# A change to a kernel

A Trainium2 kernel in raw Bass. Each change is traced through the code before it is run; then its result is given, and at the end why.

## The inputs

The reference program's inputs, by name, type and shape:

~~~text
x: float32 [8, 512, 512]
ctx_768: float32 [8, 77, 384]
L0_xattn_ln1_w: float32 [512]
L0_xattn_ln1_b: float32 [512]
L0_xattn_ln2_w: float32 [384]
L0_xattn_ln2_b: float32 [384]
L0_xattn_ln3_w: float32 [512]
L0_xattn_ln3_b: float32 [512]
L0_xattn_Wq: float32 [512, 512]
L0_xattn_Wkv: float32 [384, 1024]
L0_xattn_Wproj: float32 [512, 512]
L0_xattn_bproj: float32 [512]
L0_xattn_W1: float32 [512, 2048]
L0_xattn_b1: float32 [2048]
L0_xattn_W2: float32 [2048, 512]
L0_xattn_b2: float32 [512]
L1_xattn_ln1_g: float32 [512]
L1_xattn_ln1_b: float32 [512]
L1_xattn_ln2_g: float32 [512]
L1_xattn_ln2_b: float32 [512]
L1_xattn_ln3_g: float32 [512]
L1_xattn_ln3_b: float32 [512]
L1_xattn_sa_wq: float32 [512, 512]
L1_xattn_sa_bq: float32 [512]
L1_xattn_sa_wk: float32 [512, 512]
L1_xattn_sa_bk: float32 [512]
L1_xattn_sa_wv: float32 [512, 512]
L1_xattn_sa_bv: float32 [512]
L1_xattn_sa_wo: float32 [512, 512]
L1_xattn_sa_bo: float32 [512]
L1_xattn_ca_wq: float32 [512, 512]
L1_xattn_ca_bq: float32 [512]
L1_xattn_ca_wk: float32 [512, 384]
L1_xattn_ca_bk: float32 [512]
L1_xattn_ca_wv: float32 [512, 384]
L1_xattn_ca_bv: float32 [512]
L1_xattn_ca_wo: float32 [512, 512]
L1_xattn_ca_bo: float32 [512]
L1_xattn_mlp_w1: float32 [2048, 512]
L1_xattn_mlp_b1: float32 [2048]
L1_xattn_mlp_w2: float32 [512, 2048]
L1_xattn_mlp_b2: float32 [512]
~~~

## The kernel

This version passes the check below. Parts that the changes do not touch are left out, as marked.

~~~python
from contextlib import ExitStack
import numpy as np
import concourse.bass as bass
from concourse import mybir
F32 = mybir.dt.float32
F32R = mybir.dt.float32r
ACT = mybir.ActivationFunctionType
ALU = mybir.AluOpType
AX = mybir.AxisListType
P = 128
B, S, D = 8, 512, 512
L, CTX = 77, 384
H, HD = 16, 32
HID = 4 * D
KT = D // P
CT = CTX // P
TT = S // P
G = H // 4
# ... lines 19 to 22 left out
COLS = [("L0_ln1_w", D), ("L0_ln1_b", D), ("L0_ln2_w", CTX), ("L0_ln2_b", CTX), ("L0_ln3_w", D), ("L0_ln3_b", D),
        ("L0_b1", HID), ("L1_ln1_g", D), ("L1_ln1_b", D), ("L1_ln2_g", D), ("L1_ln2_b", D), ("L1_ln3_g", D),
        ("L1_ln3_b", D), ("L1_sa_bq", D), ("L1_sa_bk", D), ("L1_sa_bv", D), ("L1_ca_bq", D), ("L1_ca_bk", D),
        ("L1_ca_bv", D), ("L1_mlp_b1", HID)]
# ... lines 27 to 31 left out
    def __init__(self, sem, per, unit=1, skip=0, batches=None, start=0):
        self.sem, self.per, self.unit, self.skip, self.start = sem, per, unit, skip, start
        self.end = start + ((B if batches is None else batches) * per - skip) * unit
    def at(self, b, k):
        return self.start + (b * self.per + k + 1 - self.skip) * self.unit
    def no(self, i):
        return self.start + (i + 1) * self.unit
# ... lines 39 to 51 left out
    def sb(self, name, shape, dt=F32):
        if self.spots is not None:
            return self.nc.alloc_sbuf_tensor_at(f"{self.name}_{name}", shape, dt, offset=self.base + self.spots[name])
        return self.ctx.enter_context(self.nc.sbuf_tensor(f"{self.name}_{name}", shape, dt))
# ... lines 56 to 79 left out
def add_lo(nc, lo, hi, bank, bias):
    if bias is None:
        return nc.vector.tensor_tensor(lo, bank, f32(hi), ALU.subtract)
    return nc.vector.scalar_tensor_tensor(lo, bank, bias, f32(hi), ALU.add, ALU.subtract)
def diagonal(ap):
    return bass.AP(ap.tensor, ap.offset, [list(ap.ap[0]), [P + HD, 4], [1, HD]])
def weight_staging(ph, slots, chunks, parts=1):
    wt = Names()
    wt.slots = slots
    wt.ns = len(slots)
    wt.chunks = []
    wt.full = [ph.events(f"w_full{i}", 1, 16 * parts, batches=chunks // len(slots)) for i in range(len(slots))]
    wt.hi = ph.events("w_hi", batches=chunks)
    wt.lo = ph.events("w_lo", batches=chunks)
    return wt
def add_matrix(wt, w, hi, lo, scale=1.0, rows=2):
    v = w.rearrange("(c p) n -> p c n", p=P)
    for c in range(0, v.shape[1], rows):
        wt.chunks.append(([v[:, c:c + rows, :]], flat(hi[:, c:c + rows, :]), flat(lo[:, c:c + rows, :]), scale))
def load_weights(sp, wt, first, end):
    for i in range(first, end):
        if i >= wt.ns:
            sp.wait_ge(wt.lo.sem, wt.lo.at(i - wt.ns, 0))
        at = 0
# ... lines 104 to 113 left out
def weight_lo(nc, wt, i):
    _, hi, lo, scale = wt.chunks[i]
    return nc.vector.scalar_tensor_tensor(lo, wt.slots[i % wt.ns][:, 0:hi.shape[1]], scale, f32(hi),
                                          ALU.mult, ALU.subtract)
def token_buffers(ph, w, b, temps=2, residual=None, made=0, batches=B, hT=None, stores=B):
# ... lines 119 to 122 left out
    x.xs = ph.sb("xs", [P, TT, D])
    x.bias = ph.sb("bias", [P, D])
# ... lines 125 to 131 left out
    x.xr = x.xs if residual is None else residual
    loads = 2 if residual is None else 1
    x.full = [ph.events(f"xs_full{t}", loads, 16, made, batches) for t in range(TT)]
    x.stored = [ph.events(f"stored{t}", 1, 16, 0, stores) for t in range(TT)]
    x.bias_in = ph.events("bias_in", 1, 16, 0, 1)
    x.e_power = ph.events("power_set", batches=1)
    x.e_st = ph.events("ln_st", TT, 1, made * TT, batches)
# ... lines 139 to 142 left out
    x.e_tr = ph.events("ln_tr", KT, 1, made * KT, batches)
# ... lines 144 to 151 left out
def ln_stats(nc, x, t, xs=None):
    return nc.vector.bn_stats(x.stats[:, t, :], (x.xs if xs is None else xs)[:, t, :])
# ... lines 154 to 161 left out
def ln_normalise(nc, x, t, xs=None):
    xs = x.xs if xs is None else xs
    return nc.vector.tensor_scalar(xs[:, t, :], xs[:, t, :], x.mv[:, t, 0:1], x.rs[:, t:t + 1],
                                   ALU.subtract, ALU.mult)
def ln_transpose(nc, x, bank, c, ident, xs=None):
    xs = x.xs if xs is None else xs
    for t in range(TT):
        last = nc.tensor.transpose(bank[:, t * P:(t + 1) * P], xs[:, t, c * P:(c + 1) * P], ident)
# ... lines 170 to 183 left out
def feed_forward(nc, ph, block, cst, ca, x_in, x_out, ln_w, ln_b, w1, b1, w2, b2_row, emit=None):
# ... lines 185 to 187 left out
    x = token_buffers(ph, ln_w, ln_b, made=1, hT=ca.hT, stores=B if emit is None else 0)
    x_old, x_new = token_tiles(x_in), token_tiles(x_out)
    wt = weight_staging(ph, [ph.sb(f"stage{i}", [P, 2 * S]) for i in range(2)], JT, parts=2)
# ... lines 191 to 203 left out
    if emit is not None:
        h_new, xb_new = token_tiles(emit.h), token_tiles(emit.x)
        rows, hn = wt.slots[0].rearrange("p (a n) -> p a n", a=2), wt.slots[1].rearrange("p (a n) -> p a n", a=2)
        plus, xp, hn2 = ph.sb("plus", [P, D]), ph.sb("xp", [P, 2, D]), ph.sb("hn2", [P, 2, D])
# ... lines 208 to 215 left out
    def F1(pe, b, par, j):
        if b == 0:
            pe.wait_ge(wt.lo.sem, wt.lo.at(j, 0))
        if b == 0 and j == 0:
            pe.wait_ge(ca.x.e_hl.sem, ca.x.e_hl.at(B, KT - 1))
            pe.wait_ge(ca.e_ex.sem, ca.e_ex.at(B - 1, ca.TILES - 1))
# ... lines 222 to 246 left out
    def weights_hi(act, i):
        if i == 0:
            act.wait_ge(ca.e_q.sem, ca.e_q.at(B - 1, G - 1))
        if i == EARLY:
            act.wait_ge(ca.e_pv.sem, ca.e_pv.at(B - 1, CA_STEPS - 1))
        if i == FF_OVER_OUTPUT:
            act.wait_ge(ca.e_out.sem, ca.e_out.at(B - 1, TT - 1))
        act.wait_ge(wt.full[i % wt.ns].sem, wt.full[i % wt.ns].at(i // wt.ns, 0))
        weight_hi(nc, wt, i).then_inc(wt.hi.sem, wt.hi.unit)
    def lo(dve, b, j):
# ... lines 257 to 259 left out
    def weights_lo(dve, i):
        dve.wait_ge(wt.hi.sem, wt.hi.at(i, 0))
        weight_lo(nc, wt, i).then_inc(wt.lo.sem, wt.lo.unit)
    def first_weights(sp):
        sp.wait_ge(ca.x.e_tr.sem, ca.x.e_tr.at(B, KT - 1))
# ... lines 265 to 281 left out
    def h_stats(dve, b):
        for t in range(TT):
            dve.wait_ge(x.e_res.sem, x.e_res.at(b, t))
            nc.vector.bn_stats(stats2[:, t, :], x.xs[:, t, :]).then_inc(e_st2.sem, e_st2.unit)
# ... lines 286 to 288 left out
    def h_norm(dve, b, t):
        if t == 0:
            dve.wait_ge(e_rs2.sem, e_rs2.no(b))
        if b == 0 and t < 2:
            dve.wait_ge(wt.lo.sem, wt.lo.at(JT - 1, 0))
        if b * TT + t >= 2 and not apart(b, t):
            dve.wait_ge(h_stored[t % 2].sem, h_stored[t % 2].no((b * TT + t) // 2 - 1))
        nc.vector.tensor_scalar(hn_tile(b, t), x.xs[:, t, :], mv2[:, t, 0:1], rs2[:, t:t + 1],
                                ALU.subtract, ALU.mult).then_inc(e_hn.sem, e_hn.unit)
    def biased(pool, b, t):
# ... lines 299 to 301 left out
        nc.gpsimd.tensor_tensor(xp[:, t % 2, :], x.xs[:, t, :], plus[:, :], ALU.add)\
# ... lines 303 to 313 left out
    def main(sa=None):
        @block.sync
        def _(sp):
            def pro():
                sp.wait_ge(ca.x.e_xb.sem, ca.x.e_xb.at(B - 1, TT - 1))
                sp.dma_start(x.bias[:, :], b2_row.partition_broadcast(P)).then_inc(x.bias_in.sem, x.bias_in.unit)
            def body(b, par, last):
                if not last:
                    if b == 0:
                        sp.wait_ge(ca.x.e_tr.sem, ca.x.e_tr.at(B, KT - 1))
                        for t in range(TT):
                            sp.wait_ge(ca.x.stored[t].sem, ca.x.stored[t].at(B - 1, 0))
                    for t in range(TT):
                        if emit is not None and b > 0:
                            break
                        if b > 0:
                            sp.wait_ge(x.stored[t].sem, x.stored[t].at(b - 1, 0))
                        sp.dma_start(x.xs[:, t, :], x_old[b + 1, t]).then_inc(x.full[t].sem, x.full[t].unit)
                if emit is not None and b > 0:
                    for t in range(TT):
                        store_xb(sp, b - 1, t)
                    for t in range(TT):
                        store_h(sp, b - 1, t)
                        if exists(b + 1):
                            sp.dma_start(x.xs[:, t, :], x_old[b + 1, t]).then_inc(x.full[t].sem, x.full[t].unit)
                if b == 0:
                    load_weights(sp, wt, FIRST, JT)
                    if emit is not None:
                        sp.wait_ge(wt.lo.sem, wt.lo.at(JT - 1, 0))
# ... lines 343 to 348 left out
                sp.wait_ge(x.e_tr.sem, x.e_tr.at(b if last else b + 1, KT - 1))
                for t in range(TT):
                    sp.dma_start(x.xs[:, t, :], x_old[b, t]).then_inc(x.full[t].sem, x.full[t].unit)
                for t in range(TT):
# ... lines 353 to 355 left out
                    sp.dma_start(x_new[b, t], x.xs[:, t, :]).then_inc(x.stored[t].sem, x.stored[t].unit)
# ... lines 357 to 361 left out
            else:
                for t in range(TT):
                    sp.wait_ge(x.stored[t].sem, x.stored[t].at(B - 1, 0))
        @block.tensor
        def _(pe):
            def T(n, c):
                if n == 1 and c == 0:
                    pe.wait_ge(ca.x.e_res.sem, ca.x.e_res.at(B - 1, TT - 1))
# ... lines 370 to 372 left out
                ln_transpose(nc, x, T_bank[c % 2], c, cst.ident[:, :]).then_inc(x.e_tr.sem, x.e_tr.unit)
# ... lines 374 to 400 left out
        def _(act):
            def whole(n, c):
                act.wait_ge(x.e_tr.sem, x.e_tr.at(n, c))
# ... lines 404 to 426 left out
        def _(dve):
            def stat(n, t):
                dve.wait_ge(x.full[t].sem, x.full[t].at(n, 0 if n == 0 else -1))
                ln_stats(nc, x, t).then_inc(x.e_st.sem, x.e_st.unit)
            def aggregate(n):
                for t in range(TT):
                    dve.wait_ge(x.e_st.sem, x.e_st.at(n, t))
                    ln_mean(nc, x, t).then_inc(x.e_mv.sem, x.e_mv.unit)
            def normalise(n):
                dve.wait_ge(x.e_rs.sem, x.e_rs.at(n, 0))
                for t in range(TT):
                    ln_normalise(nc, x, t).then_inc(x.e_xn.sem, x.e_xn.unit)
# ... lines 439 to 443 left out
            def body(b, par, last):
                for j in range(1, JT):
                    if b == 0 and j + 1 < JT:
                        weights_lo(dve, j + 1)
                    lo(dve, b, j)
# ... lines 449 to 454 left out
                    if not last:
                        if AT - 7 <= j < AT - 3:
                            stat(b + 1, j - (AT - 7))
                        if j == AT - 3:
                            aggregate(b + 1)
                        if j == AT - 2:
                            normalise(b + 1)
# ... lines 462 to 467 left out
                if not last:
                    lo(dve, b + 1, 0)
# ... lines 470 to 514 left out
    early.F1, early.lo = F1, lo
# ... lines 516 to 536 left out
def self_attention(nc, ph, block, cst, ff, h_in, x_biased, x_out, wq, bq, wk, bk, wv, bv, wo):
    W = {n: (ph.sb(f"{n}h", [P, KT, D], F32R), ph.sb(f"{n}l", [P, KT, D], F32R)) for n in ("wq", "wk", "wv", "wo")}
# ... lines 539 to 541 left out
    V = ph.sb("V", [P, TT, 2, D], F32R)
# ... lines 543 to 553 left out
    oTh, oTl = ph.sb("oTh", [P, G, S], F32R), ph.sb("oTl", [P, G, S], F32R)
    hs, rx, rx_last = (ph.sb(n, [P, 2, D]) for n in ("hs", "rx", "rx_last"))
    hTh, hTl = ph.sb("hTh", [P, KT, S], F32R), ph.sb("hTl", [P, KT, S], F32R)
    h_old, x_res, x_new = token_tiles(h_in), token_tiles(x_biased), token_tiles(x_out)
    wt = weight_staging(ph, [ph.sb(f"raw{i}", [P, 2 * D]) for i in range(8)], 8)
# ... lines 559 to 583 left out
    no = {u: i for i, u in enumerate(units)}
# ... lines 585 to 596 left out
    stored = [ph.events(f"stored{i}", 1, 16) for i in range(2)]
    e_tr, e_hh, e_hl = ph.events("h_tr", TT), ph.events("hh", TT), ph.events("hl", TT)
# ... lines 599 to 608 left out
    e_st, e_ex = ph.events("st"), ph.events("ex")
    e_eh = {e: ph.events(f"eh_{e}") for e in ("act", "pool")}
    e_el = {e: ph.events(f"el_{e}") for e in ("dve", "pool")}
    e_pvh, e_pv = ph.events("pv_half"), ph.events("pv")
# ... lines 613 to 630 left out
    def load(sp, b, t):
        if b == B - 1 and t == 0:
            ff.emitted(sp, B - 1)
        if b * TT + t >= 2:
            sp.wait_ge(e_tr.sem, e_tr.no(b * TT + t - 2))
        sp.dma_start(hs[:, t % 2, :], h_old[b, t]).then_inc(hs_full[t % 2].sem, 16)
# ... lines 637 to 644 left out
    def h_transposed(pe, b, t):
# ... lines 646 to 657 left out
        last.then_inc(e_tr.sem, e_tr.unit)
    def h_hi(act, b, t):
        act.wait_ge(e_tr.sem, e_tr.at(b, t))
# ... lines 661 to 670 left out
    def weights_lo(dve, i):
# ... lines 672 to 674 left out
        weight_lo(nc, wt, i).then_inc(wt.lo.sem, wt.lo.unit)
# ... lines 676 to 679 left out
    def loads(sp):
        ff.emitted(sp, 0)
        sp.wait_ge(ff.x.e_hl.sem, ff.x.e_hl.at(B - 1, KT - 1))
        for t in range(2):
            load(sp, 0, t)
        weight_chunks(sp, 0, QK_CHUNKS)
        for t in range(2, TT):
            load(sp, 0, t)
        weight_chunks(sp, QK_CHUNKS, CHUNKS)
    def stacks(sp, n, group, pair):
# ... lines 690 to 692 left out
        if group >= 2:
            sp.wait_ge(e_st.sem, e_st.no(8 * (group - 2) + 4 * pair + 3))
# ... lines 695 to 711 left out
    def o_lo(dve, g):
        dve.wait_ge(e_oh.sem, e_oh.no(g))
        add_lo(nc, oTl[:, g % G, :], oTh[:, g % G, :], onorm[:, :], None).then_inc(e_ol.sem, e_ol.unit)
    def last_products(pe, quarters):
        wh, wl = W["wo"]
        for c in quarters:
# ... lines 718 to 720 left out
            for t in range(TT):
# ... lines 722 to 724 left out
                last = product(nc, last_bank(t), oTh[:, c, ts], oTl[:, c, ts], wh[:, c, :], wl[:, c, :],
# ... lines 726 to 735 left out
    def store(sp, b, t):
        sp.wait_ge(e_res.sem, e_res.at(b, t))
        sp.dma_start(x_new[b, t], residual(b, t)).then_inc(stored[t % 2].sem, 16)
    def load_residual(sp, b, t):
        if (b, t // 2) == (B - 1, 1):
            sp.wait_ge(e_pv.sem, e_pv.no(PAIRS - 1))
        elif b * TT + t >= 2:
            sp.wait_ge(stored[t % 2].sem, stored[t % 2].no((b * TT + t) // 2 - 1))
# ... lines 744 to 750 left out
    def main(ca):
        @block.sync
        def _(sp):
# ... lines 754 to 764 left out
            for t in range(2):
                load(sp, 1, t)
# ... lines 767 to 770 left out
            for b in range(B):
                for n in steps_of(b):
# ... lines 773 to 775 left out
                    if n % 2 == 0 and n >= 2:
                        line_up((n - 2) // 2)
                    for step, kind in ((2 - LEAD_S, "q"), (4 - LEAD_S, "k")):
                        if n == step:
                            for pair in range(2):
                                stacks(sp, kind, 1, pair)
                    for t in range(TT):
                        if n == SA_EMITTED[t] - LEAD_S:
                            ff.store_h(sp, B - 1, t)
                    if n == 1:
                        ff.emitted(sp, B - 1)
                    if b == B - 1 and s == CA_AHEAD.load:
# ... lines 788 to 793 stand in the diff
                        continue
                    for step, kind, ahead, g, pair in ((3, "q", 0, 2, 0), (5, "k", 0, 2, 0), (6, "q", 0, 2, 1),
                                                       (6, "k", 0, 2, 1), (10, "q", 0, 3, 0), (12, "k", 0, 3, 0),
                                                       (14, "q", 0, 3, 1), (14, "k", 0, 3, 1), (19, "q", 1, 0, 0),
                                                       (21, "k", 1, 0, 0), (22, "q", 1, 0, 1), (22, "k", 1, 0, 1),
                                                       (27, "q", 1, 1, 0), (29, "k", 1, 1, 0), (30, "q", 1, 1, 1),
                                                       (30, "k", 1, 1, 1)):
                        if step == s and exists(b + ahead):
                            stacks(sp, kind, (b + ahead) * G + g, pair)
                    if s in (12, 13) and b + 1 < B:
                        load(sp, b + 1, 2 + (12, 13).index(s))
                    if s in (15, 16) and b + 2 < B:
                        load(sp, b + 2, (15, 16).index(s))
# ... lines 807 to 814 left out
        def _(pe):
            def bank_free(u):
                if T_before.get(u):
# ... lines 818 to 820 left out
            def piece(kind, b, i, c):
# ... lines 822 to 837 left out
                else:
                    if b == 0 and i == 0 and c == 0:
                        pe.wait_ge(wt.lo.sem, wt.lo.at(CHUNKS - 1, 0))
# ... lines 841 to 844 left out
                    last = product(nc, bank[:, :], oTh[:, c, ts], oTl[:, c, ts], wh[:, c, :], wl[:, c, :],
# ... lines 846 to 859 left out
            def scores_T(n):
# ... lines 861 to 869 left out
                last.then_inc(e_st.sem, e_st.unit)
# ... lines 871 to 878 left out
            def PV(n, low):
# ... lines 880 to 902 left out
                if low:
                    last.then_inc(e_pv.sem, e_pv.unit)
                else:
                    last.then_inc(e_pvh.sem, e_pvh.unit)
            for kind, i in SA_FIRST:
                if i == 0:
                    pe.wait_ge(wt.lo.sem, wt.lo.no(2 * "qkV".index(kind) + 1))
# ... lines 910 to 912 left out
            for b in range(B):
                for n in steps_of(b):
# ... lines 915 to 936 left out
                    if b == B - 1 and n % STEPS in CA_AHEAD.transposes:
                        if n % STEPS == CA_AHEAD.transposes[0]:
                            evacuated(pe, len(units) - 2)
                            evacuated(pe, len(units) - 1)
                        ca.T(pe, 0, CA_AHEAD.transposes.index(n % STEPS))
            last_products(pe, range(KT - 1))
            ca.first_products(pe)
        @block.scalar
        def _(act):
# ... lines 946 to 952 left out
            def exp(n):
                act.wait_ge(e_st.sem, e_st.no(n))
# ... lines 955 to 958 left out
            def o_out(h):
                act.wait_ge(e_pv.sem, e_pv.no(2 * h + 1))
# ... lines 961 to 991 left out
            for b in range(B):
                for n in steps_of(b):
# ... lines 994 to 1010 left out
                    if b == B - 1 and n % STEPS - 1 in CA_AHEAD.transposes:
                        ca.whole(act, 0, CA_AHEAD.transposes.index(n % STEPS - 1))
                    if b == B - 1 and n % STEPS in CA_AHEAD.weights:
                        ca.weights_hi(act, CA_AHEAD.weights.index(n % STEPS))
            o_out(HEADS - 1)
            ca.first_high(act)
        @block.vector
        def _(dve):
# ... lines 1019 to 1025 left out
            def e_lo(n):
                by = EH_BY[n]
                dve.wait_ge(e_eh[by].sem, e_eh[by].no(kth(EH_BY, n)))
                if n >= 2:
                    dve.wait_ge(e_pv.sem, e_pv.no(n - 2))
# ... lines 1031 to 1056 left out
            for b in range(B):
                for n in steps_of(b):
# ... lines 1059 to 1084 left out
                    if b == B - 1 and s in CA_AHEAD.stats:
                        ca.statistics(dve, CA_AHEAD.stats.index(s))
                    if b == B - 1 and s in CA_AHEAD.norms:
                        ca.normalise(dve, 0, CA_AHEAD.norms.index(s))
                    if b == B - 1 and s - 1 in CA_AHEAD.transposes:
                        ca.hi(dve, 0, CA_AHEAD.transposes.index(s - 1))
                    if b == B - 1 and s in CA_AHEAD.weights:
                        ca.weights_lo(dve, CA_AHEAD.weights.index(s))
            o_inverse(GROUPS - 1, 0)
            o_inverse(GROUPS - 1, 1)
            ca.first_low(dve)
        @block.gpsimd
        def _(pool):
# ... lines 1098 to 1104 left out
            def e_lo(n):
                by = EH_BY[n]
                pool.wait_ge(e_eh[by].sem, e_eh[by].no(kth(EH_BY, n)))
                if n >= 2:
                    pool.wait_ge(e_pv.sem, e_pv.no(n - 2))
# ... lines 1110 to 1119 left out
            def place_v(b, j, tiles=slice(0, TT)):
                h = b * H + j
                pool.wait_ge(e_vl.sem, e_vl.no(b * TT + tiles.stop - 1))
                if h >= VS:
                    pool.wait_ge(e_pv.sem, e_pv.no(2 * (h - VS) + 1))
# ... lines 1125 to 1147 left out
            for b in range(B):
                for n in steps_of(b):
# ... lines 1150 to 1163 left out
                    if b == B - 1 and s in CA_AHEAD.zeros:
                        ca.zeros(pool, CA_AHEAD.zeros.index(s))
                    if b == B - 1 and s == CA_AHEAD.stats[-1] + 1:
                        ca.rsqrt(pool, 0)
                    if b == B - 1 and s - 1 in CA_AHEAD.transposes:
                        ca.lo(pool, 0, CA_AHEAD.transposes.index(s - 1))
# ... lines 1170 to 1182 left out
                    for j in range(1, H):
                        if s == PLACE.get(j, 2 * j - 8):
# ... lines 1185 to 1187 left out
    sa = Names()
    sa.loads, sa.h_transposed, sa.h_hi, sa.h_lo = loads, h_transposed, h_hi, h_lo
    sa.weights_hi, sa.weights_lo = weights_hi, weights_lo
    sa.stored, sa.e_unit, sa.e_pv, sa.e_vst, sa.e_qkl = stored, e_unit, e_pv, e_vst, e_qkl
    sa.keys_done, sa.units_done, sa.last_pair = done("k", B - 1, G - 1), e_unit.no(len(units) + TT - 1), PAIRS - 1
    sa.values_placed, sa.e_res, sa.e_mx = e_vst.at(B - 1, H), e_res, e_mx
    sa.last_products, sa.last_residual = last_products, last_residual
    sa.last_residuals, sa.last_stores = last_residuals, last_stores
    sa.last_high, sa.last_low = lambda act: o_hi(act, GROUPS - 1), lambda dve: o_lo(dve, GROUPS - 1)
    return sa, main
def context_kv(nc, name, cst, ctx_in, layers):
    with ExitStack() as ctx:
        ph = Phase(nc, ctx, name)
# ... lines 1201 to 1205 left out
        W = [[(ph.sb(f"w{n}h{i}", [P, CT, D], F32R), ph.sb(f"w{n}l{i}", [P, CT, D], F32R)) for n in "kv"]
             for i in range(NL)]
        wt = weight_staging(ph, [ph.sb(f"stage{i}", [P, CT * D]) for i in range(4)], 4)
# ... lines 1209 to 1211 left out
        ko, vo = ph.sb("ko", [P, 2, 2, GL]), ph.sb("vo", [L, 2, 2, D])
# ... lines 1213 to 1216 left out
        e_st, e_mv, e_ve, e_rs, e_pw = (ph.events(n) for n in ("st", "mv", "ve", "rs", "pw"))
# ... lines 1218 to 1220 left out
        e_hi, e_lo = ph.events("hi"), ph.events("lo")
# ... lines 1222 to 1224 left out
        no = {u: i for i, u in enumerate(units)}
# ... lines 1226 to 1261 left out
        def _(pe):
            cst.wait_ident(pe)
            pe.wait_ge(e_x.sem, e_x.no(0))
            for u, (kind, layer, i) in enumerate(units):
# ... lines 1266 to 1276 left out
                elif kind == "K":
                    if i == 0:
                        pe.wait_ge(e_lo.sem, e_lo.no(no["T", layer, 5]))
                        pe.wait_ge(wt.lo.sem, wt.lo.no(2 * layer))
# ... lines 1281 to 1285 left out
                else:
                    if i == 0:
                        pe.wait_ge(wt.lo.sem, wt.lo.no(2 * layer + 1))
# ... lines 1289 to 1295 left out
        def _(act):
# ... lines 1297 to 1300 left out
            for u, (kind, layer, i) in enumerate(units):
# ... lines 1302 to 1309 left out
                if kind in "KV":
                    n = outs[kind].index((kind, layer, i))
                    stored = (k_stored if kind == "K" else v_stored)[n % 2]
                    if n >= 2:
                        act.wait_ge(stored.sem, stored.no(n // 2 - 1))
# ... lines 1315 to 1318 left out
        def _(dve):
            def weights_lo(i):
                dve.wait_ge(wt.hi.sem, wt.hi.no(i))
                weight_lo(nc, wt, i).then_inc(wt.lo.sem, wt.lo.unit)
            def statistics():
                for b in range(B):
                    nc.vector.bn_stats(stats[:, b, :], x[:, b, :]).then_inc(e_st.sem, e_st.unit)
                for b in range(B):
                    dve.wait_ge(e_st.sem, e_st.no(b))
                    nc.vector.bn_aggr(mv[:, b, :], stats[:, b, :]).then_inc(e_mv.sem, e_mv.unit)
            def normalise(b):
                if b == 0:
                    dve.wait_ge(e_rs.sem, e_rs.no(0))
                nc.vector.tensor_scalar(xn[:, b, :], x[:, b, :], mv[:, b, 0:1], rs[:, b, :],
                                        ALU.subtract, ALU.mult).then_inc(e_xn.sem, e_xn.unit)
            cst.wait_cols(dve)
            dve.wait_ge(e_x.sem, e_x.no(0))
            for u, (kind, layer, i) in enumerate(units):
                if (kind, layer, i) == ("K", 0, 0):
                    weights_lo(0)
                    statistics()
                if kind == "K" and layer == 0:
                    normalise(i)
                if (kind, layer, i) in (("K", 0, 4), ("V", 0, 3), ("V", 0, 6)):
                    weights_lo((4, 3, 6).index(i) + 1)
                hi, lo = high(kind, layer, i), low(kind, layer, i)
                if kind == "T" and layers[layer].ln:
# ... lines 1346 to 1353 left out
                    nc.vector.tensor_tensor(lo, tmp[:, i % 2, :], f32(hi), ALU.subtract).then_inc(e_lo.sem, e_lo.unit)
# ... lines 1355 to 1359 left out
                add_lo(nc, lo, hi, bank_of(u), bias).then_inc(e_lo.sem, e_lo.unit)
        @block.gpsimd
        def _(pool):
            nc.gpsimd.memset(power[:, :, :], -0.5).then_inc(e_pw.sem, e_pw.unit)
            pool.wait_ge(e_mv.sem, e_mv.no(B - 1))
            nc.gpsimd.tensor_scalar(ve[:, :, 0], mv[:, :, 1], EPS, 1.0, ALU.add, ALU.mult)\
                .then_inc(e_ve.sem, e_ve.unit)
            pool.wait_ge(e_ve.sem, e_ve.no(0))
            pool.wait_ge(e_pw.sem, e_pw.no(0))
            nc.gpsimd.tensor_tensor(rs[:, :, 0], ve[:, :, 0], power[:, :, 0], ALU.pow).then_inc(e_rs.sem, e_rs.unit)
CHUNK = (P, P, GL - 2 * P)
CA_STEPS = G * len(CHUNK)
# ... lines 1372 to 1381 stand in the diff
FF_SPOTS = {"Wh": 0, "Wl": 65536, "gf": 131072, "gh": 135168, "gl": 139264, "stage0": 143360, "stage1": 147456,
            "bias": 151552, "htmp": 153600, "hn2": 165888, "xs": 190464, "plus": 198656, "xp": 200704, "stats": 207616,
# ... lines 1384 to 1390 stand in the diff
SA_SPOTS = {"wqh": 0, "wkh": 8192, "wvh": 16384, "woh": 24576, "stack_q": 32768, "stack_k": 49152, "wql": 65536,
            "wkl": 73728, "wvl": 81920, "wol": 90112, "parts_q": 98304, "parts_k": 102400, "V": 106496, "Eh": 122880,
            "E": 131072, "El": 143360, "osb": 151552, "hs": 153600, "hTh": 157696, "oTh": 165888, "hTl": 174080,
            "oTl": 182272, "rx": 190464, "OLN": 194560, "Vst": 200704, "rx_last": 200704, "onorm": 208384,
            "nmax": 210432, "mm": 210464, "mT": 210528, "bqs": 211040, **{f"raw{i}": 65536 + 4096 * i for i in range(8)}}
FF_OVER_OUTPUT = 4
def ca_pieces():
    quarters = [(*u, c) for u in CA_ORDER for c in range(KT)]
    halves = [[] for _ in range(2 * CA_STEPS)]
    for i, q in enumerate(quarters):
        halves[i * 2 * CA_STEPS // len(quarters)].append(q)
# ... lines 1402 to 1405 left out
        at = j * L
# ... lines 1407 to 1412 left out
def cross_attention(nc, ph, block, cst, hT, sa, x_in, x_out, keys, values, ln_w, ln_b, wq, bq, bv, wo, bo_row):
    W = {n: (ph.sb(f"{n}h", [P, KT, D], F32R), ph.sb(f"{n}l", [P, KT, D], F32R)) for n in ("wq", "wo")}
    stage = ph.sb("stage", [P, 2, 2 * D])
    wt = weight_staging(ph, [ph.sb(f"raw{i}", [P, 2 * D]) for i in range(2)] + [stage[:, i, :] for i in range(2)], 4)
    add_matrix(wt, wq, *W["wq"], SCALE)
    add_matrix(wt, wo, *W["wo"])
    WQ, WO = 2, 4
    Kb = ph.sb("Kb", [P, 2, 2 * G, 4, L], F32R)
    Vb = ph.sb("Vb", [P, 2, len(CHUNK), 2 * G, P], F32R)
    qTh, qTl = ph.sb("qTh", [P, G, S], F32R), ph.sb("qTl", [P, G, S], F32R)
    Pr = ph.sb("Pr", [P, G, TT, GL])
    PTh, PTl = (ph.sb(n, [P, 2, S], F32R) for n in ("PTh", "PTl"))
    nmax, rsum, rinv = (ph.sb(n, [P, G, TT, 4]) for n in ("nmax", "rsum", "rinv"))
# ... lines 1426 to 1432 stand in the diff
    pj, s_bank, t_bank, o_bank = ph.banks("pj", 2), ph.banks("s", 2), ph.banks("t", 2), ph.banks("o", 2)
    xr_full = [ph.events(f"xr_full{t}", 1, 16) for t in range(TT)]
    ZEROS = 8
    e_zero = ph.events("zero", ZEROS, batches=1)
    e_bqs = ph.events("bqs_set", batches=0 if bq is None else 1)
    e_kb = ph.events("kb", 1, 16 * 4)
    e_vb = ph.events("vb", 1, 16 * 6)
    e_q = ph.events("q", G)
    e_qh, e_ql = ph.events("qh", G), ph.events("ql", G)
    e_s = ph.events("s", TILES)
    e_mx = ph.events("mx", TILES)
# ... lines 1444 to 1449 left out
    e_pv = ph.events("pv", CA_STEPS)
# ... lines 1451 to 1463 left out
    no = {u: i for i, u in enumerate(units)}
# ... lines 1465 to 1473 left out
        t = -(-2 * half // 3)
        t = t + LEAD if 3 * t // 2 == half else None
        return None if t is None or t >= B * TILES else divmod(t, TILES)
    def before(b, s):
        return (b, s - 1) if s else (b - 1, TILES - 1)
    def chunk(v):
        return v // C, v % C, CHUNK[v % C]
    SUM_BY = ("dve", "dve", "dve", "dve")
    LAST_TILE = (B - 1, 3 * (TILES - LEAD) // 2)
    STATS, NORMS, BIAS = (13, 14, 15, 16), (19, 20, 21, 22), (1, 3, 9, 14)
    def sum_no(b, s):
# ... lines 1485 to 1497 stand in the diff
        if n >= 2:
            sp.wait_ge(e_s.sem, e_s.at(n - 2, TILES - 1))
        if n >= 1:
            sp.wait_ge(e_kb.sem, e_kb.at(n - 1, 0))
        for j in range(4):
            rows = slice(HD * j, HD * (j + 1))
            sp.dma_start(f32(Kb[rows, n % 2, :, j, :]), keys[rows, :, n * L:(n + 1) * L])\
                .then_inc(e_kb.sem, 16)
    def place_v(sp, n):
        if n >= 2:
            sp.wait_ge(e_pv.sem, e_pv.at(n - 2, CA_STEPS - 1))
# ... lines 1509 to 1516 left out
        at = turn[kind, b, i]
# ... lines 1518 to 1524 left out
    def T(pe, b, c):
# ... lines 1526 to 1531 left out
        ln_transpose(nc, x, T_bank(b, c), c, cst.ident[:, :], x_of(b)).then_inc(x.e_tr.sem, x.e_tr.unit)
# ... lines 1533 to 1538 left out
    def piece(pe, kind, b, i, c):
# ... lines 1540 to 1552 left out
        else:
            if b == 0 and i == 0 and c == 0:
                pe.wait_ge(wt.lo.sem, wt.lo.no(WO - 1))
# ... lines 1556 to 1559 left out
            last = product(nc, bank[:, :], oTh[:, b % 2, c, ts], oTl[:, b % 2, c, ts], wh[:, c, :], wl[:, c, :],
# ... lines 1561 to 1567 left out
    def whole(act, n, c):
        act.wait_ge(x.e_tr.sem, x.e_tr.at(n, c))
# ... lines 1570 to 1579 left out
    def stat(dve, n, t):
        dve.wait_ge(x.full[t].sem, x.full[t].at(n, 0))
        ln_stats(nc, x, t, x_of(n)).then_inc(x.e_st.sem, x.e_st.unit)
    def aggregate(dve, n):
        for t in range(TT):
            dve.wait_ge(x.e_st.sem, x.e_st.at(n, t))
            ln_mean(nc, x, t).then_inc(x.e_mv.sem, x.e_mv.unit)
    def normalise(dve, n, t):
        if t == 0:
            dve.wait_ge(x.e_rs.sem, x.e_rs.at(n, 0))
        ln_normalise(nc, x, t, x_of(n)).then_inc(x.e_xn.sem, x.e_xn.unit)
# ... lines 1591 to 1593 left out
    def weights_lo(dve, i):
        dve.wait_ge(wt.hi.sem, wt.hi.no(i))
        weight_lo(nc, wt, i).then_inc(wt.lo.sem, wt.lo.unit)
    def rsqrt(pool, n):
        if n == 0:
            ln_power(nc, x).then_inc(x.e_power.sem, x.e_power.unit)
            pool.wait_ge(x.e_power.sem, x.e_power.no(0))
        pool.wait_ge(x.e_mv.sem, x.e_mv.at(n, TT - 1))
        ln_eps(nc, x).then_inc(x.e_ve.sem, x.e_ve.unit)
        pool.wait_ge(x.e_ve.sem, x.e_ve.at(n, 0))
        ln_rsqrt(nc, x).then_inc(x.e_rs.sem, x.e_rs.unit)
    def lo(pool, n, c):
        pool.wait_ge(x.e_hh.sem, x.e_hh.at(n, c))
        ln_lo(nc, x, c).then_inc(x.e_hl.sem, x.e_hl.unit)
    def first_loads(sp):
        if sa is not None:
            sp.wait_ge(sa.e_unit.sem, sa.keys_done)
# ... lines 1611 to 1616 stand in the diff
        place_v(sp, 0)
        place_k(sp, 1)
    def zeros(pool, i):
        if sa is not None and i == 0:
            pool.wait_ge(sa.e_unit.sem, sa.keys_done)
        if sa is not None and i == 2:
            pool.wait_ge(sa.e_vst.sem, sa.values_placed)
        if sa is not None and i == 6:
            pool.wait_ge(sa.e_unit.sem, sa.units_done)
        part = slice(i % 2 * G, (i % 2 + 1) * G)
        at = Kb[:, (i - 2) // 2, part, :, :] if 2 <= i < 6 else Vb[:, i // 6, :, part, :]
        nc.gpsimd.memset(f32(at), 0.0).then_inc(e_zero.sem, e_zero.unit)
    def statistics(dve, t):
        if t == 0 and bq is not None:
            nc.vector.tensor_scalar(bqs[:, :], bq, SCALE, None, ALU.mult).then_inc(e_bqs.sem, e_bqs.unit)
        stat(dve, 0, t)
        if t == TT - 1:
            aggregate(dve, 0)
    def first_products(pe):
        pe.wait_ge(wt.lo.sem, wt.lo.no(WQ - 1))
# ... lines 1637 to 1649 left out
    def main(ff):
        x.next_ln = ff.ln
        @block.sync
        def _(sp):
            def load_again(b, t):
                if b > 0:
                    sp.wait_ge(x.stored[t].sem, x.stored[t].at(b - 1, 0))
                sp.dma_start(x.xr[:, t, :], x_old[b, t]).then_inc(xr_full[t].sem, xr_full[t].unit)
            def store(b, t):
                sp.wait_ge(x.e_res.sem, x.e_res.at(b, t))
                sp.dma_start(x_new[b, t], x.xr[:, t, :]).then_inc(x.stored[t].sem, x.stored[t].unit)
            if sa is None:
# ... lines 1662 to 1681 stand in the diff
                if b > 0:
                    if b > 1:
# ... lines 1684 to 1693 stand in the diff
                    load_again(b, 0)
                if exists(b + 2):
                    place_k(sp, b + 2)
                if b == B - 1:
                    ff.first_weights(sp)
                if b > 0:
                    store(b - 1, 2)
                    load_again(b, 1)
                    store(b - 1, 3)
                    load_again(b, 2)
            load_again(B - 1, 3)
# ... lines 1705 to 1708 left out
        def _(pe):
            def scores(b, s):
# ... lines 1711 to 1715 left out
                if sa is not None and (b, s) == (0, 0):
                    pe.wait_ge(sa.e_mx.sem, sa.e_mx.no(sa.last_pair))
# ... lines 1718 to 1720 left out
                kh, kl = (Kb[:, b % 2, a * G + g, :, :].rearrange("p j l -> p (j l)") for a in range(2))
# ... lines 1722 to 1734 left out
            def PV(b, v):
# ... lines 1736 to 1743 left out
                product(nc, o_bank[g % 2][:, :], Vb[0:n, b % 2, c, g, :], Vb[0:n, b % 2, c, G + g, :],
                        PTh[0:n, v % 2, :], PTl[0:n, v % 2, :], c == 0, c == C - 1).then_inc(e_pv.sem, e_pv.unit)
# ... lines 1746 to 1785 left out
        def _(act):
            def exp(b, s):
# ... lines 1788 to 1791 left out
                for j in range(4):
                    keys = slice(j * L, (j + 1) * L)
                    last = nc.scalar.activation(Pr[:, g, qt, keys], s_bank[s % 2][:, keys], ACT.Exp,
# ... lines 1795 to 1797 left out
            def p_hi(b, v):
                n = CHUNK[v % C]
                act.wait_ge(e_tp.sem, e_tp.at(b, v))
                if b * CA_STEPS + v >= 2:
                    act.wait_ge(e_pv.sem, e_pv.no(b * CA_STEPS + v - 2))
                add_hi(nc, PTh[0:n, v % 2, :], t_bank[turn["P", b, v] % 2][0:n, :], None).then_inc(e_ph.sem, e_ph.unit)
            def o_hi(b, g):
                act.wait_ge(e_pv.sem, e_pv.at(b, C * g + C - 1))
                if sa is not None and b == 0 and g == 0:
                    for i in range(2):
                        act.wait_ge(sa.stored[i].sem, sa.stored[i].no(B * TT // 2 - 1))
# ... lines 1809 to 1816 left out
            if sa is None:
                for i in range(WQ):
# ... lines 1819 to 1829 left out
            for b in range(B):
                for half in range(HALVES):
# ... lines 1832 to 1842 left out
                    if b == 0 and half in WO_HALVES:
                        weights_hi(act, WQ + WO_HALVES.index(half))
# ... lines 1845 to 1850 left out
        def _(dve):
# ... lines 1852 to 1861 left out
            def inverse(b, s):
                if SUM_BY[s % 4] == "act":
                    dve.wait_ge(e_ex.sem, e_ex.at(b, s))
                else:
                    dve.wait_ge(e_sum.sem, e_sum.no(sum_no(b, s)))
                nc.vector.reciprocal(rinv[:, s // TT, s % TT, :], rsum[:, s // TT, s % TT, :])\
                    .then_inc(e_ri.sem, e_ri.unit)
            def p_lo(b, v):
                n = CHUNK[v % C]
                dve.wait_ge(e_ph.sem, e_ph.at(b, v))
                add_lo(nc, PTl[0:n, v % 2, :], PTh[0:n, v % 2, :], t_bank[turn["P", b, v] % 2][0:n, :], None)\
# ... lines 1873 to 1878 stand in the diff
                dve.wait_ge(x.e_xb.sem, x.e_xb.at(b, t))
                dve.wait_ge(e_out.sem, e_out.at(b, t))
                add_out(nc, x, pj[no["O", b, t] % 2], t).then_inc(x.e_res.sem, x.e_res.unit)
            def finish(kind, b, i):
                if kind == "Q":
                    q_lo(dve, b, i)
                else:
                    add_output(b, i)
            cst.wait_cols(dve)
            if sa is None:
                for t in range(TT):
                    statistics(dve, t)
                for t in range(TT):
                    normalise(dve, 0, t)
                for c in range(KT):
                    hi(dve, 0, c)
                for i in range(WQ):
# ... lines 1896 to 1901 stand in the diff
                    inverse(0, s - 1)
                if s == 1:
                    for u in CA_FIRST[2:]:
# ... lines 1905 to 1918 stand in the diff
                    if tile:
                        maximum(*tile)
                    if complete(b, half):
                        o_lo(*complete(b, half))
                    if half % 2:
                        p_lo(b, half // 2)
                    if half - 1 in T_HALVES:
                        hi(dve, b + 1, T_HALVES.index(half - 1))
                    for u in evacs[b * HALVES + half]:
                        finish(*u)
                    if tile:
# ... lines 1930 to 1934 left out
                    if b == 0 and half in WO_HALVES:
                        weights_lo(dve, WQ + WO_HALVES.index(half))
                    if b == B - 1 and half in FF_WEIGHTS:
                        ff.weights_lo(dve, FF_WEIGHTS.index(half))
                    if b + 2 <= B:
                        if half in STATS:
                            stat(dve, b + 2, STATS.index(half))
                        if half == STATS[-1] + 1:
                            aggregate(dve, b + 2)
                        if half in NORMS:
                            normalise(dve, b + 2, NORMS.index(half))
# ... lines 1946 to 1948 left out
            ff.lo(dve, 0, 0)
# ... lines 1950 to 1952 left out
        def _(pool):
# ... lines 1954 to 1963 left out
                                        ALU.mult).then_inc(e_pn.sem, e_pn.unit)
            def bias(b, t):
                pool.wait_ge(xr_full[t].sem, xr_full[t].at(b, 0))
                add_bias(nc, x, t).then_inc(x.e_xb.sem, x.e_xb.unit)
            if sa is None:
                for i in range(6):
                    zeros(pool, i)
                rsqrt(pool, 0)
                for c in range(KT):
                    lo(pool, 0, c)
            for s in range(LEAD - 1):
# ... lines 1975 to 1983 stand in the diff
                    tile = tile_at(b * HALVES + half)
                    if tile:
                        row_sum(*before(*tile))
                        normal(*before(*before(*tile)))
                    if (b, half) == LAST_TILE:
                        row_sum(B - 1, TILES - 1)
                        normal(B - 1, TILES - 2)
                        normal(B - 1, TILES - 1)
                    if half - 1 in T_HALVES:
                        lo(pool, b + 1, T_HALVES.index(half - 1))
                    if half in BIAS and b > 0:
                        bias(b - 1, BIAS.index(half))
                    if half == STATS[-1] + 2 and b + 2 <= B:
                        rsqrt(pool, b + 2)
            for t in range(TT):
# ... lines 1999 to 2005 stand in the diff
    ca.e_s, ca.e_q, ca.e_ex, ca.e_pv, ca.e_out = e_s, e_q, e_ex, e_pv, e_out
    return ca, main
class Constants:
    def __init__(self, nc, ctx, cols):
        self.nc = nc
        self.ident = ctx.enter_context(nc.sbuf_tensor("ident", [P, P], F32))
        self.cols = ctx.enter_context(nc.sbuf_tensor("cols", [P, NCOL], F32))
        self.s_ident, self.s_cols = (ctx.enter_context(nc.semaphore(n)) for n in ("s_ident", "s_cols"))
        with nc.Block() as block:
            @block.gpsimd
            def _(pool):
# ... lines 2017 to 2028 left out
        at, n = COL_AT[name]
        return self.cols[:, at:at + n]
def layers(nc, cst, first_ca, first_ff, self_att, second_ca, second_ff):
    with ExitStack() as ctx:
# ... lines 2033 to 2037 left out
        with ExitStack() as ca_ph.ctx:
            ca, ca_main = cross_attention(nc, ca_ph, block, cst, hT, None, *first_ca)
        with ExitStack() as ff_ph.ctx:
            ff, ff_main = feed_forward(nc, ff_ph, block, cst, ca, *first_ff)
# ... lines 2042 to 2052 left out
def program(nc, a, out):
    with ExitStack() as ctx:
        cst = Constants(nc, ctx, a["cols"])
        c = cst.col
        x = [a["x"]] + [nc.dram_tensor(f"x_{i}", (B * S, D), F32).ap() for i in range(1, 5)] + [out]
        emit = Names()
        emit.h, emit.x = (nc.dram_tensor(n, (B * S, D), F32).ap() for n in ("x_2_normalised", "x_2_biased"))
        emit.w_row, emit.b_row, emit.plus_row = a["L1_ln1_g"], a["L1_ln1_b"], a["L1_sa_bo"]
        first, second = Names(), Names()
        first.ln, first.wk, first.bk = (c("L0_ln2_w"), c("L0_ln2_b")), a["L0_wkv"][:, 0:D], None
        first.wv = a["L0_wkv"][:, D:2 * D]
        second.ln, second.wk, second.bk, second.wv = None, a["L1_ca_wk"], c("L1_ca_bk"), a["L1_ca_wv"]
        for i, layer in enumerate((first, second)):
            layer.k_out = nc.dram_tensor(f"L{i}_keys", (P, 2 * G, B * L), F32).ap()
            layer.v_out = nc.dram_tensor(f"L{i}_values", (L, B, 2 * G, P), F32).ap()
        context_kv(nc, "kv", cst, a["ctx"], (second, first))
        layers(nc, cst,
# ... lines 2070 to 2074 left out
               (x[3], x[4], second.k_out, second.v_out, c("L1_ln2_g"), c("L1_ln2_b"), a["L1_ca_wq"], c("L1_ca_bq"),
                c("L1_ca_bv"), a["L1_ca_wo"], a["L1_ca_bo"]),
               (x[4], x[5], c("L1_ln3_g"), c("L1_ln3_b"), a["L1_w1"], c("L1_mlp_b1"), a["L1_w2"], a["L1_b2"]))
def kernel(**inputs):
# ... lines 2079 to 2081 left out
    arrays = {
        "x": v["x"].reshape(B * S, D), "ctx": v["ctx_768"],
# ... lines 2084 to 2095 left out
    out = nc.dram_tensor("out", (B * S, D), F32, kind="ExternalOutput").ap()
    program(nc, aps, out)
    r = run_bass_kernel_spmd(nc, [{f"in_{k}": w for k, w in arrays.items()}], core_ids=[0])
    return r.results[0]["out"].reshape(B, S, D)
~~~

## The check

Each version is built for the chip and then run in the instruction-level simulator with its race detector on. The run must end, and the outputs must be finite and agree with the reference within bounds. A version can fail by a data race, a semaphore race, a deadlock, NaN or inf, wrong values, a read of memory that it has not written, or a refusal by the build. The simulator fills memory that was never written with NaN and refuses most reads of bytes that still belong to an earlier tile.

## Change 1, to the kernel above

~~~diff
--- before.py
+++ after.py
@@ -788,6 +788,8 @@
                         ca.first_loads(sp)
                     if b == B - 1 and s == CA_AHEAD.keys:
                         ca.first_keys(sp)
+                    if b == B - 1 and s == CA_AHEAD.second:
+                        ca.second_loads(sp)
                     if n in (4, 5):
                         load_residual(sp, 0, n - 4)
                     if n < 0:
@@ -1372,10 +1374,11 @@
 CA_ORDER = [("Q", 0, 3), ("O", -1, 0), ("O", -1, 1), ("Q", 1, 0), ("O", -1, 2), ("Q", 1, 1), ("O", -1, 3), ("Q", 1, 2)]
 CA_FIRST = [("Q", 0, g) for g in range(3)]
 T_HALVES = (3, 4, 5, 6)
+FIRST_STATS, FIRST_NORMS = 0, 2
 CA_AHEAD = Names()
 CA_AHEAD.load, CA_AHEAD.stats, CA_AHEAD.norms = 10, (12, 13, 14, 15), (17, 18, 19, 20)
 CA_AHEAD.transposes, CA_AHEAD.weights = (21, 22, 23, 24), (26, 27)
-CA_AHEAD.zeros, CA_AHEAD.keys = (20, 21, 23, 24, 25, 26), 28
+CA_AHEAD.zeros, CA_AHEAD.keys, CA_AHEAD.second = (20, 21, 23, 24, 25, 26), 28, 29
 LAST_PAIRS = 12
 WO_HALVES = (9, 12)
 FF_WEIGHTS = (13, 16)
@@ -1384,7 +1387,7 @@
             "mv": 207712, "ve": 207744, "rs": 207776, "power": 207808, "stats2": 207840, "mv2": 207936, "ve2": 207968,
             "rs2": 208000}
 CA_SPOTS = {"wqh": 0, "Vb": 8192, "Pr": 32768, "woh": 57344, "wql": 65536, "qTh": 73728, "xs_first": 73728,
-            "oTl": 81920, "raw0": 81920, "raw1": 86016, "Kb": 98304, "wol": 122880, "PTh": 131072, "PTl": 135168,
+            "oTl": 81920, "raw0": 81920, "raw1": 86016, "xs_second": 81920, "Kb": 98304, "wol": 122880, "PTh": 131072, "PTl": 135168,
             "xs": 143360, "bias": 151552, "htmp": 153600, "hTh": 157696, "stage": 165888, "hTl": 174080,
             "qTl": 182272, "oTh": 190464, "nmax": 206848, "rsum": 207104, "rinv": 207360, "bqs": 211072,
             "stats": 211104, "mv": 211200, "ve": 211232, "rs": 211264, "power": 211296}
@@ -1426,7 +1429,7 @@
     bqs = ph.sb("bqs", [P, KT])
     oTh, oTl = ph.sb("oTh", [P, 2, G, S], F32R), ph.sb("oTl", [P, 2, G, S], F32R)
     x = token_buffers(ph, ln_w, ln_b, residual=stage[:, :, :].rearrange("p a (b d) -> p (a b) d", b=2), batches=B + 1, hT=hT)
-    xs_first = ph.sb("xs_first", [P, TT, D])
+    xs_first, xs_second = (ph.sb(n, [P, TT, D]) for n in ("xs_first", "xs_second"))
     x_old, x_new = token_tiles(x_in), token_tiles(x_out)
     TILES, C = G * TT, len(CHUNK)
     HALVES = 2 * CA_STEPS
@@ -1485,13 +1488,14 @@
         per = TT - SUM_BY.count("act")
         return (b * TILES + s) // TT * per + sum(by != "act" for by in SUM_BY[:s % TT])
     def x_of(n):
-        return xs_first if n == 0 else x.xs
+        return (xs_first, xs_second, x.xs)[min(n, 2)]
     def load(sp, n, t):
         if n == B:
             sp.wait_ge(x.stored[t].sem, x.stored[t].at(0, 0))
-        if sa is not None and t == 0 and n in (0, 1, B - 1):
+        if sa is not None and t == 0 and n in (0, 1, 2, B - 1):
+            stores = {0: 1, 1: 2, 2: B - 1}.get(n, B) * TT // 2 - 1
             for i in range(2):
-                sp.wait_ge(sa.stored[i].sem, sa.stored[i].no({0: 1, 1: (B - 1) * TT // 2 - 1}.get(n, B * TT // 2 - 1)))
+                sp.wait_ge(sa.stored[i].sem, sa.stored[i].no(stores))
         sp.dma_start(x_of(n)[:, t, :], x_new[0, t] if n == B else x_old[n, t])\
             .then_inc(x.full[t].sem, x.full[t].unit)
     def place_k(sp, n):
@@ -1611,6 +1615,10 @@
         for t in range(TT):
             load(sp, 0, t)
         load_weights(sp, wt, 0, WQ)
+    def second_loads(sp):
+        sp.wait_ge(wt.lo.sem, wt.lo.no(WQ - 1))
+        for t in range(TT):
+            load(sp, 1, t)
     def first_keys(sp):
         sp.wait_ge(e_zero.sem, e_zero.no(5))
         place_k(sp, 0)
@@ -1662,20 +1670,17 @@
                 first_loads(sp)
                 first_keys(sp)
                 load_weights(sp, wt, WQ, WO)
-            sp.wait_ge(x.e_tr.sem, x.e_tr.at(0, KT - 1))
-            if sa is not None:
+                second_loads(sp)
+            else:
                 sa.last_residuals(sp)
                 sp.wait_ge(sa.e_pv.sem, sa.e_pv.no(sa.last_pair))
             for t in range(TT):
-                load(sp, 1, t)
+                load(sp, 2, t)
             if sa is not None:
                 sp.wait_ge(sa.e_unit.sem, sa.units_done)
                 load_weights(sp, wt, WQ, WO)
                 sa.last_stores(sp)
             sp.dma_start(x.bias[:, :], bo_row.partition_broadcast(P)).then_inc(x.bias_in.sem, x.bias_in.unit)
-            sp.wait_ge(wt.lo.sem, wt.lo.no(WO - 1))
-            for t in range(TT):
-                load_again(0, t)
             sp.wait_ge(e_zero.sem, e_zero.no(ZEROS - 1))
             place_v(sp, 1)
             for b in range(B):
@@ -1684,10 +1689,14 @@
                         load_again(b - 1, 3)
                     if exists(b + 1):
                         place_v(sp, b + 1)
-                if b + 2 <= B:
+                if b > 0 and b + 2 <= B:
                     sp.wait_ge(x.e_tr.sem, x.e_tr.at(b + 1, KT - 1))
                     for t in range(TT):
                         load(sp, b + 2, t)
+                if b == 0:
+                    sp.wait_ge(wt.lo.sem, wt.lo.no(WO - 1))
+                    for t in range(TT):
+                        load_again(0, t)
                 if b > 0:
                     store(b - 1, 0)
                     store(b - 1, 1)
@@ -1873,6 +1882,8 @@
                     .then_inc(e_pl.sem, e_pl.unit)
             def o_lo(b, g):
                 dve.wait_ge(e_oh.sem, e_oh.at(b, g))
+                if (b, g) == (0, 0):
+                    dve.wait_ge(x.e_tr.sem, x.e_tr.at(1, KT - 1))
                 add_lo(nc, oTl[:, b % 2, g, :], oTh[:, b % 2, g, :], o_bank[g % 2][:, :],
                        None if bv is None else bv[:, g:g + 1]).then_inc(e_ol.sem, e_ol.unit)
             def add_output(b, t):
@@ -1896,6 +1907,9 @@
                     weights_lo(dve, i)
                 first_low(dve)
             for s in range(LEAD):
+                if s == FIRST_NORMS:
+                    for t in range(TT):
+                        normalise(dve, 1, t)
                 maximum(0, s)
                 if s:
                     row_sum(0, s - 1)
@@ -1905,14 +1919,13 @@
                         finish(*u)
                 if s == 1 and sa is not None:
                     sa.last_low(dve)
+                if s == FIRST_STATS:
+                    for t in range(TT):
+                        stat(dve, 1, t)
+                    aggregate(dve, 1)
                 if s in (3, LEAD - 1) and sa is not None:
                     for t in range(2):
                         sa.last_residual(dve, 2 * (s == LEAD - 1) + t)
-            for t in range(TT):
-                stat(dve, 1, t)
-            aggregate(dve, 1)
-            for t in range(TT):
-                normalise(dve, 1, t)
             for b in range(B):
                 for half in range(HALVES):
                     tile = tile_at(b * HALVES + half)
@@ -1975,9 +1988,10 @@
                 row_sum(0, s)
                 if s:
                     normal(0, s - 1)
+                if s == FIRST_NORMS - 1:
+                    rsqrt(pool, 1)
             for i in range(6, ZEROS):
                 zeros(pool, i)
-            rsqrt(pool, 1)
             pool.wait_ge(x.bias_in.sem, x.bias_in.no(0))
             for b in range(B):
                 for half in range(HALVES):
@@ -1999,7 +2013,8 @@
                 bias(B - 1, t)
     ca = Names()
     ca.x, ca.hT, ca.TILES = x, hT, TILES
-    ca.first_loads, ca.first_keys, ca.zeros, ca.statistics, ca.rsqrt = first_loads, first_keys, zeros, statistics, rsqrt
+    ca.first_loads, ca.first_keys, ca.second_loads = first_loads, first_keys, second_loads
+    ca.zeros, ca.statistics, ca.rsqrt = zeros, statistics, rsqrt
     ca.normalise, ca.T, ca.whole, ca.hi, ca.lo = normalise, T, whole, hi, lo
     ca.weights_hi, ca.weights_lo = weights_hi, weights_lo
     ca.first_products, ca.first_high, ca.first_low = first_products, first_high, first_low
~~~

### Trace

1. The hunks in order.
   - SA sync loop: `ca.second_loads(sp)` is added on the last batch at `s == CA_AHEAD.second`.
   - Constants: `FIRST_STATS, FIRST_NORMS = 0, 2` and `CA_AHEAD.second = 29`.
   - `CA_SPOTS`: `xs_second` at 81920.
   - `x_of`: batch 0 in `xs_first`, batch 1 in `xs_second`, later batches in `x.xs`.
   - `load`: new `sa.stored` thresholds for n = 0, 1, 2, B-1.
   - `second_loads`: a `wt.lo` wait, then four `load(sp, 1, t)`.
   - CA sync prologue: the `x.e_tr.at(0, KT - 1)` wait goes; `load(sp, 1, t)` becomes `load(sp, 2, t)`; `load_again(0, t)` leaves the prologue.
   - CA sync body: refills start at b > 0, and `load_again(0, t)` comes in at b == 0.
   - `o_lo`: a wait on `x.e_tr.at(1, KT - 1)` at (0, 0).
   - DVE prologue: the batch 1 norm moves to s = 2, its statistics to s = 0.
   - Pool prologue: `rsqrt(pool, 1)` moves to s = 1.
   - The export of `second_loads`.

2. Space of `xs_second`. [P, TT, D] in fp32 is 4*512*4 = 8192 bytes, so it covers 81920 to 90112. `raw0` is 81920 to 86016 and `raw1` 86016 to 90112. `oTl` is 2*4*512*4 = 16384 bytes, 81920 to 98304, so `oTl[:, 0]` lies exactly under `xs_second`. `Kb` starts at 98304. No byte lies beyond what `raw0`, `raw1` and `oTl` already used.

3. Can the batch 1 load overwrite raw weights still being read? Slots are raw0, raw1, stage0, stage1. `wq` has KT = 4 rows in steps of 2, hence chunks 0 and 1 in raw0 and raw1; `wo` takes the stage slots. `second_loads` waits `wt.lo.no(WQ - 1)`, value 2 in the first cross-attention. Each `weights_lo` waits for its `wt.hi` first, so both readers of both chunks have finished. Closed by that wait.

4. Can `oTl[:, 0]` be written while `xs_second` is still read? Its first writer is `o_lo(0, 0)`, which now waits `x.e_tr.at(1, KT - 1)`: the fourth group of transposes of batch 1. `ln_transpose` reads `x_of(1)`, the last use of those tokens from that buffer. Later g follow the wait on the same DVE queue. The new wait covers the overlay.

5. Does that wait hang DVE? T(1, c) belongs to halves 3 to 6, and `hi(dve, 1, c)` to halves 4 to 7. `o_lo(0, 0)` needs the third PV of batch 0. T(1, 3)'s own bank wait is for the evacuation of an earlier T bank. The definition of `complete` and the PE order are left out, so the exact half cannot be set; no printed line shows a cycle.

6. Moved statistics. At s = 0, DVE runs `stat(1, t)` for four t and `aggregate(1)`; at s = 2, `normalise(1, t)` waits `x.e_rs.at(1, 0)`. Pool runs `rsqrt(pool, 1)` at s = 1, after `row_sum(0, 1)` and `normal(0, 0)`. DVE issues `maximum(0, 1)` and `inverse(0, 0)` at s = 1, before the norm at s = 2. So Pool's work up to s = 1 depends on nothing behind DVE's s = 2 wait. `mv` and `rs` of batch 0 were read by `normalise(0)`, and DVE's waits in `hi(dve, 0, c)` follow those reads. No hang shows here.

7. New `sa.stored` thresholds. n = 1 gives 2*4//2 - 1 = 3, so four stores on each parity semaphore: batches 0 and 1. n = 2 gives 7*2 - 1 = 13, batches 0 to 6. n = B - 1 gives 15, all of them. Each covers the rows read. `x.xs` at 143360 overlays SA `El`; the prologue still waits `sa.e_pv.no(sa.last_pair)` when `sa` is present, so that overlay keeps its guard.

8. Removed wait in the prologue: `sp.wait_ge(x.e_tr.sem, x.e_tr.at(0, KT - 1))`. It put the batch 1 loads behind DVE's consumption of batch 0's `x.full[t]` value. Is batch 0 against batch 1 still ordered on that semaphore? `second_loads` waits on `wt.lo.no(WQ - 1)`. For `sa is None`, DVE runs `statistics(dve, t)`, with its `x.full` waits, before `weights_lo(dve, i)`; in SA, stats are at 12 to 15 and weights at 26, 27. So every batch 0 `x.full[t]` wait has passed before a batch 1 load is issued. That pair is closed.

9. Is batch 1 against batch 2 ordered on the same semaphore? Both use `.then_inc(x.full[t].sem, x.full[t].unit)` with unit 16. With a residual, `loads = 1`, and `made = 0`, so batch 1 is `at(1, 0)` = 32 and batch 2 is 48. First cross-attention (`sa is None`), SP by hand: `first_loads`, `first_keys`, `load_weights(sp, wt, WQ, WO)`, then `second_loads`: wait `wt.lo` 2, `load(1, 0)` to `load(1, 3)`. The `else` branch is skipped. Next statement: `load(sp, 2, 0)` to `load(sp, 2, 3)`. Inside `load`, the n == B wait does not apply and the `sa` waits are off. No wait of any kind separates `load(1, 0)` from `load(2, 0)`.

10. What the consumer sees: `dve.wait_ge(x.full[0].sem, 32)` in `stat(1, 0)`. The semaphore stands at 16 when both DMAs are in flight, and each adds its 16 as separate +1s per DMA engine. The Trainium skill's DMA page states that a DMA's engines finish independently, that completion is not FIFO per issuing engine, and that two DMAs in flight on one semaphore let the later one's early increments fill the earlier one's count. The destinations differ (`xs_second` and `x.xs`), so no buffer hazard orders them either. The value 32 can be met by, say, 15 increments of load 1 and one of load 2. `bn_stats` may then read bytes of `xs_second` that have not landed.

11. Could DVE have passed the 32 wait before `load(2, t)` is issued? That would need SP to wait on something after `stat(1, t)`. SP's last wait, `wt.lo` 2, is raised by `weights_lo(dve, 1)`, which precedes `stat(dve, 1, t)` on DVE. So nothing orders it. The same kernel elsewhere separates such loads: `place_k` has `sp.wait_ge(e_kb.sem, e_kb.at(n - 1, 0))`, and refills wait `x.e_tr.at(b + 1, KT - 1)`.

12. Second cross-attention: between the two loads stand `sa.last_residuals`, `sa.e_pv` and `sa.stored` waits. None of the printed ones depends on `x.full[t].at(1, 0)`, since `stat(1, t)` is in the CA prologue. The first instance is already decisive.

13. Moved `load_again(0, t)`: it keeps `wt.lo.no(WO - 1)`, and `bias(0, t)` only runs during b = 1. At b = 0 SP's body no longer loads batch 2, which the prologue did. Batch 3 at b = 1 waits `e_tr.at(2, KT - 1)`, which follows `stat(2, t)`. Those counts are consistent.

14. Weighing. Overlay, thresholds and moved norms close on printed lines. The unordered pair `load(1, t)` and `load(2, t)` on one semaphore follows from program order on every schedule of the first cross-attention, and a detector that checks which increments can meet a wait should report it at `stat(1, t)`. A read race on `xs_second` is the consequence of the same fault and ranks behind it. The forecast is a semaphore race.

Verdict before the run: it fails with a semaphore race (chance of passing: 10 in 100).

### Result

The version failed with a semaphore race.

~~~text
SemaphoreRace: DVE (I-5172) waits for semaphore $108 L0ca_xs_full0 >= 32, which can be met by SP (I-1011) (incremented it to 32) and also by SP (I-1015) (incremented it to 48): on hardware the wait may pass after either.
~~~

## Trying a fix

Step 9 found it: the wait of DVE (I-5172) for `L0ca_xs_full0` (semaphore $108) >= 32 counts I-1011, but I-1015's rise to 48 is unordered. SP must see 32 before each `load(sp, 2, t)`. Inside `load`, one wait covers four tiles and both cross-attentions.

~~~diff
--- before.py
+++ after.py
@@ -1497,4 +1497,6 @@
             for i in range(2):
                 sp.wait_ge(sa.stored[i].sem, sa.stored[i].no(stores))
+        if n == 2:
+            sp.wait_ge(x.full[t].sem, x.full[t].at(1, 0))
         sp.dma_start(x_of(n)[:, t, :], x_new[0, t] if n == B else x_old[n, t])\
             .then_inc(x.full[t].sem, x.full[t].unit)
~~~

Batch 2's increments now follow the 32 that DVE counts, whether or not DVE has passed its own wait. SP waits only for DMAs it already issued in `second_loads`, so this wait closes no cycle and changes no count or buffer. Later loads stay behind `x.e_tr`. What remains is a fault the first one hid, above all the `o_lo(0, 0)` wait, whose half rests on left-out lines. Chance of passing: 86 in 100.

The patched version passed the check.

The pass confirms that the race at 32 is gone and that the check finds no further fault behind it, the `o_lo(0, 0)` wait included; the patched version was not run on a chip. The patch cures the fault. "SP must see 32" is too strong: an SP wait on an event after DVE's wait would also do. It gives up one overlap: each tile's batch 2 load is issued only after its batch 1 load has landed.

## Why change 1 failed

The deciding rule is in the Trainium skill's DMA page: engines finish independently, so with two DMAs in flight on one semaphore the later one's increments can fill the earlier one's count. An uncounted increment is safe when it is ordered after the wait or after the increments that the wait counted.

Before the change batch 2 was loaded in the body at b = 0, behind `x.e_tr.at(1, KT - 1)`. A chip could run `bn_stats` on bytes of `xs_second` that have not landed (not run).

The trace in hindsight. The forecast was right, and for the real cause: steps 9 to 11 hold.

Step 1 is false in part: "new `sa.stored` thresholds for n = 0, 1, 2, B-1". For n = 0 the value is 1 before and after, and for B-1 it is 15 both times; only n = 1 (13 to 3) and n = 2 (no wait before, now 13) alter.

Step 5 rested on left-out lines; the patched version ran to the end without a deadlock. Step 12 rested on them too, since `last_residuals` is not printed; the failing result names only `L0ca`, and the patched wait in `load` covers both cross-attentions.

To carry over. When a prefetch is moved earlier and its old wait is dropped, check that the DMA before it on the same counting semaphore has landed or been consumed, or the wait for the earlier count can be met by the later DMA's increments.
